# A change to a kernel

A Trainium2 kernel in raw Bass. Each change is traced through the code before it is run; then its result is given, and at the end why.

## The inputs

From the reference program:

~~~python
kernel_name = 'mk_adaln_d1_jaxref_r4_d2d41f'
~~~

The reference program's inputs, by name, type and shape:

~~~text
L0_attn_X: float32 [4, 512, 512]
L0_attn_W_in: float32 [512, 1536]
L0_attn_b_in: float32 [1536]
L0_attn_W_out: float32 [512, 512]
L0_attn_b_out: float32 [512]
L0_attn_gamma: float32 [512]
L0_attn_beta: float32 [512]
L0_ffn_W_up: float32 [512, 512]
L0_ffn_W_down: float32 [512, 512]
L0_ffn_W_gate: float32 [8, 512]
L0_ffn_W_expert: float32 [512, 512]
L0_c: float32 [4, 512]
L0_wmod: float32 [512, 3072]
~~~

## The kernel

This version passes the check below. Parts that the changes do not touch are left out, as marked.

~~~python
import concourse.bass as bass
from concourse import mybir
from contextlib import ExitStack
P = 128
B, S, D = 4, 512, 512
NT = S // P
NC = D // P
ROT = D // 4
NE = 8
NCOMP = 6
EPS = 1e-5
MIN_GATE = 0.25
IDENTITY_WEIGHT = 0.5
COL_GAMMA, COL_BETA, COL_BQ, COL_C, COL_WG = 0, NC, 2 * NC, 3 * NC, 3 * NC + NC * B
# ... lines 15 to 30 stand in the diff
    ALU = mybir.AluOpType
    ACT = mybir.ActivationFunctionType
    x_rows = X.rearrange("b (t p) d -> (b t) p d", p=P)
# ... lines 34 to 38 left out
    ctx = ExitStack()
    with ctx:
        def sb(name, shape, dt=f32):
# ... lines 42 to 50 stand in the diff
        g_hi = sb("g_hi", [P, NC, S], f32r)
        g_lo = sb("g_lo", [P, NC, S], f32r)
        xs = sb("xs", [P, B * NT * D])
        hb = sb("hb", [P, 2, NT, D])
# ... lines 55 to 57 left out
        gate_bc = sb("gate_bc", [P, B * D])
# ... lines 59 to 62 left out
        es = v_sb
        prod = sb("prod", [P, D + 2 * ROT])
        cross = sb("cross", [P, 2 * ROT])
        acc = sb("acc", [P, D + 2 * ROT])
        sc0 = prod[:, 0:D].rearrange("p (k m) -> p k m", k=NC)
        rows = v_sb[0:64, 0, :]
        mod_raw, mod_abs, mod_sign, gate_rows = (stage[:, 1, i * D:(i + 1) * D] for i in range(4))
        col = sb("col", [P, COLS])
        idn = sb("idn", [P, P])
# ... lines 72 to 93 left out
        rnm = sb("rnm", [P, 2, 2])
        wgt = sb("wgt", [P, 2])
        sqj = sb("sqj", [P, D], mybir.dt.bfloat16)
# ... lines 97 to 105 stand in the diff
        tex = sb("tex", [P, NT, 2])
        tsum = sb("tsum", [P, NT])
        trec = sb("trec", [P, NT])
        trw = sb("trw", [P, NT, 2])
        rsum = sb("rsum", [P, NT])
        ps = ctx.enter_context(nc.psum_tensor("ps", [P, 8, 512], f32))
# ... lines 112 to 122 left out
        ca_in = sem("ca_in")
        ga_in = sem("ga_in")
        gb_in = [sem(f"gb_in{b}") for b in range(B)]
# ... lines 126 to 132 stand in the diff
        sign_s, gate_s = sem("sign_s"), sem("gate_s")
        modt_ps, col_sb = sem("modt_ps"), sem("col_sb")
        t0_full = sem("t0_full")
        whi_k, whi_v = sem("whi_k"), sem("whi_v")
        whi = sem("whi")
        wlo = sem("wlo")
        wlo_q = sem("wlo_q")
        wlo_k, wlo_v = sem("wlo_k"), sem("wlo_v")
        wlo_out = sem("wlo_out")
        wlo_expert, wlo_down = sem("wlo_expert"), sem("wlo_down")
# ... lines 143 to 150 stand in the diff
        xst_s, xmv_s, xve_s, xrs_s = (sem(n) for n in ("xst_s", "xmv_s", "xve_s", "xrs_s"))
        xnm_s = sem("xnm_s")
        xn_s = sem("xn_s")
# ... lines 154 to 158 left out
        t_ps, t_full, t_his, t_los = (sem(n) for n in ("t_ps", "t_full", "t_his", "t_los"))
# ... lines 160 to 164 left out
        kprod, kcross, krot, kacc = (sem(n) for n in ("kprod", "kcross", "krot", "kacc"))
        a_ps, a_sb, ab_sb = sem("a_ps"), sem("a_sb"), sem("ab_sb")
        q_ps, q_full, q_his, q_los = (sem(n) for n in ("q_ps", "q_full", "q_his", "q_los"))
# ... lines 168 to 174 stand in the diff
        d_ps, d_y, out_s = sem("d_ps"), sem("d_y"), sem("out_s")
        eg_s = sem("eg_s")
        last_out = sem("last_out")
        out_dma = sem("out_dma")
        block = ctx.enter_context(nc.Block())
        def wait(eng, s, v):
            if v > 0:
# ... lines 182 to 187 stand in the diff
            return hb[:, g % 2, t, :]
        def kv_pair(b, t):
# ... lines 190 to 195 left out
                    return n
            return None
# ... lines 198 to 203 stand in the diff
        def _(sp):
            sp.dma_start(col[:], cols).then_inc(col_in, 16)
# ... lines 206 to 212 left out
            sp.dma_start(idn[:], ident).then_inc(ident_in, 16)
            for k in range(NC):
                for i in range(2):
                    sp.dma_start(w_raw[i][:, k * D:(k + 1) * D], w[i][:, k * D:(k + 1) * D]).then_inc(wkv_in[k][i], 16)
# ... lines 217 to 227 left out
            def load_gate_b(b):
                sp.wait_ge(x2_dve, b * 2 + 2)
                sp.wait_ge(x2_pool, b * 2 + 2)
                sp.dma_start(gate_bc[:, b * D:(b + 1) * D],
# ... lines 232 to 239 left out
            sp.wait_ge(wlo_k, NC)
            sp.dma_start(MODS[2][1], wmod[MODS[2][0]]).then_inc(wm_in[MODS[2][0]], 16)
            sp.wait_ge(wlo_v, NC)
            sp.dma_start(MODS[3][1], wmod[MODS[3][0]]).then_inc(wm_in[MODS[3][0]], 16)
            sp.dma_start(w_raw[2], w[2]).then_inc(w_in[2], 16)
# ... lines 245 to 247 left out
            sp.dma_start(w_raw[3], w[3]).then_inc(w_in[3], 16)
# ... lines 249 to 252 left out
            for b in range(B):
                sp.dma_start(gate_bc[:, b * D:(b + 1) * D],
# ... lines 255 to 258 left out
            sp.dma_start(w_raw[4], w[4]).then_inc(w_in[4], 16)
            sp.wait_ge(wlo_out, NC)
            sp.dma_start(w_raw[5], w[5]).then_inc(w_in[5], 16)
# ... lines 262 to 265 left out
            sp.wait_ge(wlo, 1)
            sp.dma_start(w_raw[6], w[6]).then_inc(w_in[6], 16)
            load_gate_b(B - 1)
            for i in range((B - 1) * NT):
                sp.wait_ge(out_s, i + 1)
                sp.dma_start(out_rows[i], xs[:, i * D:(i + 1) * D]).then_inc(out_dma, 16)
            for i, (t, part, _) in enumerate(LAST_PARTS):
                sp.wait_ge(last_out, i + 1)
                sp.dma_start(out_rows[(B - 1) * NT + t][:, part], xs[:, tok(B - 1, t)][:, part]).then_inc(out_dma, 16)
            sp.wait_ge(out_dma, ((B - 1) * NT + len(LAST_PARTS)) * 16)
        @block.gpsimd
        def _(pool):
# ... lines 278 to 284 left out
            def rstd_h(g, t0, n):
                pool.wait_ge(hve_s, g * NT + t0 + n)
# ... lines 287 to 294 stand in the diff
                    low_chunk(i, k, s)
            def low_kv(i, k):
                pool.wait_ge(whi_v if i else whi_k, k + 1)
                low_chunk(i, k, wlo_v if i else wlo_k)
            def low_q(k):
                pool.wait_ge(whi, 1)
                low_chunk(2, k, wlo_q)
            def weight(b, t):
                n = b * NT + t
                pool.wait_ge(nsq_s, n * 2 + 2)
                wait(pool, wgt_s, n - 1)
                power(rnm[:, t % 2, :], nsq[:, t % 2, :], 2, rnm_s)
                pool.wait_ge(rnm_s, n + 1)
                wait(pool, kacc, n - 1)
                nc.gpsimd.tensor_tensor(wgt[:, t % 2:t % 2 + 1], rnm[:, t % 2, 0:1], rnm[:, t % 2, 1:2],
                                        ALU.mult).then_inc(wgt_s, 1)
            def x2_out(b, t):
                pool.wait_ge(o_y, b * NT + t + 1)
                h = h_row_of(b, t)
                nc.gpsimd.tensor_tensor(h, h, gate_bc[:, b * D:(b + 1) * D], ALU.mult).then_inc(og_pool, 1)
                pool.wait_ge(og_pool, b * 2 + t - 1)
                nc.gpsimd.tensor_tensor(xs[:, tok(b, t)], xs[:, tok(b, t)], h, ALU.add).then_inc(x2_pool, 1)
            def base(g, t):
                pool.wait_ge(z_s, g * NT + t + 1)
                h = h_row_of(g, t)
                nc.gpsimd.tensor_tensor(h, h, bo_bc[:], ALU.add).then_inc(base_s, 1)
            def scale_rows(g, t):
# ... lines 322 to 326 left out
                nc.gpsimd.tensor_tensor(h_row_of(g, t), z[:, t, :], ca_bc[:], ALU.mult).then_inc(scaled_s, 1)
            def attention(b):
# ... lines 329 to 362 left out
                if b == 0:
                    pool.wait_ge(bo_in, 16)
                    pool.wait_ge(wlo_out, NC)
                    for t in range(NT):
                        base(0, t)
                if b < B - 1:
# ... lines 369 to 375 stand in the diff
            rstd_h(0, 0, 1)
            low_kv(1, 0)
# ... lines 378 to 389 left out
            low_part(6, whi, (5,) * NC, wlo_down)
# ... lines 391 to 393 left out
        def _(act):
            def split_hi(i):
                act.wait_ge(w_in[i], 16)
                if i in (4, 5):
# ... lines 398 to 404 stand in the diff
                k_rows, v_rows = ps[:, kv_pair(b, t)[0], :], v_sb[:, t % 2, :]
                for i, (src, ready) in enumerate(((k_rows, kb_s), (v_rows, kv_sb))):
                    act.wait_ge(ready, n + 1)
                    wait(act, nsq_s, n * 2 + i)
                    nc.scalar.activation(sqj[:], src, ACT.Square,
# ... lines 410 to 416 stand in the diff
                bank = ps[:, T_BANKS[t % 2], :]
                for c in range(NC):
                    part = bank[:, c * P:(c + 1) * P]
                    nc.scalar.activation(part, part, ACT.Identity, bias=col[:, COL_BETA + c:COL_BETA + c + 1],
                                         scale=col[:, COL_GAMMA + c:COL_GAMMA + c + 1]).then_inc(t0_full, 1)
                act.wait_ge(t0_full, (t + 1) * NC)
                nc.scalar.activation(t_hi[:, 0, :, t * P:(t + 1) * P], bank.rearrange("p (c s) -> p c s", c=NC),
                                     ACT.Copy).then_inc(t_his, 1)
            def x_sums(g):
                act.wait_ge(x_in, g * 16)
                for t in range(NT):
                    wait(act, xsum_s, (g - 2) * 2 * NT + t)
                    nc.scalar.activation(xjunk[:], xs[:, tok(g, t)], ACT.Identity,
                                         accum_out=xsum[:, t:t + 1]).then_inc(xsum_s, 1)
            def x_squares(g):
                act.wait_ge(xmn_s, g - 1)
                for t in range(NT):
                    act.wait_ge(xsum_s, (g - 2) * 2 * NT + NT + t)
                    nc.scalar.activation(xjunk[:], xs[:, tok(g, t)], ACT.Square, bias=xmn[:, t:t + 1],
                                         accum_out=xss[:, t:t + 1]).then_inc(xsum_s, 1)
            def normalise_x(g):
                wait(act, t_ps, g * NC)
                act.wait_ge(xnm_s, g)
                for t in range(NT):
                    nc.scalar.activation(z[:, t, :], xs[:, tok(g, t)], ACT.Identity, bias=xnm[:, t:t + 1],
                                         scale=xrs[:, t:t + 1]).then_inc(xn_s, 1)
            def normalise(g, t0, n):
                act.wait_ge(hnm_s, g * NT + t0 + n)
                if t0 == 0:
                    wait(act, t_ps, g * NC)
                for t in range(t0, t0 + n):
                    src = h_row_of(g, t) if g < B else xs[:, tok(g - B, t)]
                    nc.scalar.activation(z[:, t, :], src, ACT.Identity, bias=hnm[:, t:t + 1],
                                         scale=hrs[:, t:t + 1]).then_inc(z_s, 1)
            def t_evac(g, c):
# ... lines 452 to 454 left out
                if g >= B:
                    j = (g - B) * NC + c
                    scale, bias = cb_col[:, j:j + 1], sb_col[:, j:j + 1]
                else:
                    scale, bias = col[:, COL_GAMMA + c:COL_GAMMA + c + 1], col[:, COL_BETA + c:COL_BETA + c + 1]
                nc.scalar.activation(whole, whole, ACT.Identity, bias=bias, scale=scale).then_inc(t_full, 1)
                act.wait_ge(t_full, n + 1 - NC)
                nc.scalar.activation(t_hi[:, g % 2, c, :], whole, ACT.Copy).then_inc(t_his, 1)
            def q_evac(b, c):
                n = b * NC + c
                act.wait_ge(q_ps, n + 1)
                if c == 0:
                    act.wait_ge(ab_sb, b + 1)
                whole = ps[:, Q_BANKS[c], :]
                nc.scalar.activation(whole, whole, ACT.Identity,
                                     bias=ab_col[:, c:c + 1], scale=a_col[:, c:c + 1]).then_inc(q_full, 1)
                act.wait_ge(q_full, n + 1)
                nc.scalar.activation(g_hi[:, c, :], whole, ACT.Copy).then_inc(q_his, 1)
# ... lines 473 to 488 stand in the diff
                t0_evac(2)
                t0_evac(3)
                split_hi(2)
                norm_sums(0, 1)
                normalise(1, 0, 2)
                act.wait_ge(mod_ps, 2)
                nc.scalar.activation(mod_abs, ps[:, MOD_BANK, :], ACT.Abs, scale=2.0).then_inc(abs_s, 1)
                act.wait_ge(abs_s, 1)
                nc.scalar.activation(mod_raw, ps[:, MOD_BANK, :], ACT.Copy).then_inc(mod_row_s, 1)
                normalise(1, 2, 2)
# ... lines 499 to 508 left out
            def attention(b):
# ... lines 510 to 516 left out
                if b < B - 1:
                    normalise(b + 1, 0, 2)
                norm_sums(b, 2)
                if b < B - 1:
                    normalise(b + 1, 2, 2)
                else:
                    normalise(B, 0, NT)
# ... lines 524 to 527 left out
                    t_evac(b + 1, c)
                if b + 2 < B:
# ... lines 530 to 537 stand in the diff
            for k in range(2):
                split_hi_kv(0, k)
                split_hi_kv(1, k)
            split_hi_kv(0, 2)
            normalise(0, 0, 1)
            act.wait_ge(mod_ps, 1)
            nc.scalar.activation(rows, ps[0:64, MOD_BANK, :], ACT.Identity, bias=row_bias, scale=half[0:64, 0:1]).then_inc(mod_sb, 1)
# ... lines 545 to 547 left out
            normalise(0, 1, 1)
            split_hi_kv(1, 3)
            normalise(0, 2, 1)
            t0_evac(1)
            normalise(0, 3, 1)
            first_attention()
            for b in range(1, B):
# ... lines 555 to 575 stand in the diff
            for c in range(NC):
                q_evac(B - 1, c)
# ... lines 578 to 581 left out
        def _(dve):
            v = nc.vector
# ... lines 584 to 595 stand in the diff
                    v.bn_stats(xst[:, t, :], xs[:, tok(g, t)]).then_inc(xst_s, 1)
            def x_aggr(g):
# ... lines 598 to 601 left out
                v.tensor_scalar(xve[:], xmv[:, :, 1], EPS, None, ALU.add).then_inc(xve_s, 1)
            def x_mean(g):
                dve.wait_ge(xsum_s, (g - 2) * 2 * NT + NT)
                v.tensor_scalar(xmn[:], xsum[:], -1.0 / D, None, ALU.mult).then_inc(xmn_s, 1)
            def x_var(g):
                dve.wait_ge(xsum_s, (g - 1) * 2 * NT)
                v.tensor_scalar(xve[:], xss[:], 1.0 / D, EPS, ALU.mult, ALU.add).then_inc(xve_s, 1)
            def x_shift(g):
                dve.wait_ge(xrs_s, g + 1)
                wait(dve, xn_s, (g - 1) * NT)
                if g < 2:
                    v.scalar_tensor_tensor(xnm[:], xmv[:, :, 0], -1.0, xrs[:], ALU.mult, ALU.mult).then_inc(xnm_s, 1)
                else:
                    dve.wait_ge(xmn_s, g - 1)
                    v.tensor_tensor(xnm[:], xmn[:], xrs[:], ALU.mult).then_inc(xnm_s, 1)
            def h_row(g, t):
# ... lines 618 to 622 left out
                v.tensor_tensor(h, h, sa_bc[:], ALU.add).then_inc(h1_s, 1)
# ... lines 624 to 626 left out
            def x2_rows(g, t):
                if t == 0:
                    dve.wait_ge(x2_dve, (g - B + 1) * 2)
                    dve.wait_ge(x2_pool, (g - B + 1) * 2)
                v.bn_stats(hst[:, t, :], xs[:, tok(g - B, t)]).then_inc(hst_s, 1)
            def h_aggr(g, t0, n):
# ... lines 633 to 636 left out
                v.tensor_scalar(hve[:, t0:t0 + n], hmv[:, t0:t0 + n, 1], EPS, None, ALU.add).then_inc(hve_s, n)
            def h_shift(g, t0, n):
                dve.wait_ge(hrs_s, g * NT + t0 + n)
                v.scalar_tensor_tensor(hnm[:, t0:t0 + n], hmv[:, t0:t0 + n, 0], -1.0, hrs[:, t0:t0 + n],
                                       ALU.mult, ALU.mult).then_inc(hnm_s, n)
            def t0_split(t):
                dve.wait_ge(t_his, t + 1)
                at = slice(t * P, (t + 1) * P)
                v.tensor_tensor(t_lo[:, 0, :, at], ps[:, T_BANKS[t % 2], :].rearrange("p (c s) -> p c s", c=NC),
                                t_hi[:, 0, :, at].bitcast(f32), ALU.subtract).then_inc(t_los, 1)
            def t_split(g, c):
                dve.wait_ge(t_his, g * NC + c + 1)
                v.tensor_tensor(t_lo[:, g % 2, c, :], ps[:, T_BANKS[c % 2], :], t_hi[:, g % 2, c, :].bitcast(f32),
                                ALU.subtract).then_inc(t_los, 1)
            def kv_rows(b, t):
# ... lines 652 to 654 left out
                v.tensor_tensor(ps[:, k_bank, :], ps[:, k_bank, :], bkv_bc[:, 0, :], ALU.add).then_inc(kb_s, 1)
                wait(dve, nsq_s, (n - 1) * 2)
                v.tensor_tensor(v_sb[:, t % 2, :], ps[:, v_bank, :], bkv_bc[:, 1, :], ALU.add).then_inc(kv_sb, 1)
            def kv_products(b, t):
# ... lines 659 to 662 left out
                v.tensor_tensor(cross[:, 0:ROT], k[:, 0:ROT], val[:, ROT:2 * ROT], ALU.mult).then_inc(kcross, 1)
                v.tensor_tensor(cross[:, ROT:2 * ROT], k[:, ROT:2 * ROT], val[:, 0:ROT], ALU.mult).then_inc(kcross, 1)
                wait(dve, kacc, n)
                v.tensor_tensor(prod[:, 0:D], k, val, ALU.mult).then_inc(kprod, 1)
                dve.wait_ge(kcross, n * 2 + 2)
                v.tensor_tensor(prod[:, D + ROT:D + 2 * ROT], cross[:, 0:ROT], cross[:, ROT:2 * ROT],
                                ALU.add).then_inc(krot, 1)
                dve.wait_ge(kprod, n + 1)
                v.tensor_tensor(prod[:, D:D + ROT], prod[:, 0:ROT], prod[:, ROT:2 * ROT], ALU.subtract).then_inc(krot, 1)
                dve.wait_ge(krot, n * 3 + 2)
                v.tensor_tensor(prod[:, D:D + 2 * ROT], prod[:, D:D + 2 * ROT], rot_sb[:, t, :],
                                ALU.mult).then_inc(krot, 1)
            def kv_sum(b, t):
# ... lines 676 to 678 left out
                if t == 0:
                    wait(dve, a_ps, b)
                    v.tensor_scalar(acc[:], prod[:], wgt[:, 0:1], None, ALU.mult).then_inc(kacc, 1)
                else:
                    dve.wait_ge(kacc, n)
                    v.scalar_tensor_tensor(acc[:], prod[:], wgt[:, t % 2:t % 2 + 1], acc[:],
                                           ALU.mult, ALU.add).then_inc(kacc, 1)
            def a_pairs(b):
                dve.wait_ge(kacc, b * NT + NT)
                blocks = acc[:].rearrange("p (g i r) -> p g i r", g=3, i=2)
                v.tensor_tensor(fold, blocks[:, 0:3:2, 0, :], blocks[:, 0:3:2, 1, :], ALU.add).then_inc(afold, 1)
                dve.wait_ge(afold, b * 3 + 1)
                v.tensor_tensor(pair[:, 0, :], fold[:, 0, :], fold[:, 1, :], ALU.add).then_inc(afold, 1)
                v.tensor_tensor(pair[:, 1, :], fold[:, 0, :], fold[:, 1, :], ALU.subtract).then_inc(afold, 1)
            def a_evac(b):
                dve.wait_ge(a_ps, b + 1)
                v.tensor_scalar(a_col[:], ps[:, SUM_BANK, 0:NC], 1.0 - IDENTITY_WEIGHT, IDENTITY_WEIGHT,
                                ALU.mult, ALU.add).then_inc(a_sb, 1)
                dve.wait_ge(a_sb, b + 1)
                v.tensor_tensor(ab_col[:], a_col[:], col[:, COL_BQ:COL_BQ + NC], ALU.mult).then_inc(ab_sb, 1)
            def q_split(b, c):
                dve.wait_ge(q_his, b * NC + c + 1)
                v.tensor_tensor(g_lo[:, c, :], ps[:, Q_BANKS[c], :], g_hi[:, c, :].bitcast(f32),
                                ALU.subtract).then_inc(q_los, 1)
            def o_evac(b, t):
# ... lines 704 to 707 left out
                v.tensor_tensor(h, ps[:, O_BANKS[t], :], h, ALU.add).then_inc(o_y, 1)
            def x2_out(b, t):
# ... lines 710 to 713 left out
                v.tensor_tensor(xs[:, tok(b, t)], xs[:, tok(b, t)], h, ALU.add).then_inc(x2_dve, 1)
# ... lines 715 to 766 left out
            def attention(b):
# ... lines 768 to 779 left out
                else:
                    for t in range(NT):
                        x2_rows(B, t)
# ... lines 783 to 820 left out
            v.tensor_scalar(sc_t[:, 1, :], sc_t[:, 0, :], 1.0, None, ALU.add).then_inc(c_steps, 1)
            dve.wait_ge(c_steps, 1)
            v.reciprocal(sc_t[:, 2, :], sc_t[:, 1, :]).then_inc(c_steps, 1)
            dve.wait_ge(c_steps, 2)
            first = col[:, COL_C:COL_C + NC * B].rearrange("p (k b) -> p k b", k=NC)[:, :, 0:1]
# ... lines 826 to 834 stand in the diff
                v.bn_stats(xst[:, t, :], xs[:, tok(0, t)]).then_inc(xst_s, 1)
            x_aggr(0)
            dve.wait_ge(ca1_s, 1)
            for t in range(NT):
                v.scalar_tensor_tensor(h_row_of(0, t), xs[:, tok(0, t)], xmv[:, t, 0:1], ps[:, 2, :],
                                       ALU.subtract, ALU.mult).then_inc(scaled0_s, 1)
            def h_row0(t):
# ... lines 842 to 845 left out
                h = h_row_of(0, t)
                v.scalar_tensor_tensor(h, h, xrs[:, t:t + 1], ps[:, 3, :], ALU.mult, ALU.add).then_inc(h1_s, 1)
# ... lines 848 to 855 stand in the diff
                dve.wait_ge(sign_s, 1)
                v.scalar_tensor_tensor(gate_rows, mod_abs, 2 * MIN_GATE, mod_sign, ALU.max, ALU.mult).then_inc(gate_s, 1)
            def mod_cols():
                dve.wait_ge(modt_ps, 1)
                turned = ps[:, MODT_BANK, :].rearrange("p (c j b) -> p j b c", c=NC, j=4)
                v.tensor_scalar(cb_col[:].rearrange("p (b c) -> p b c", c=NC), turned[:, 2, 0:B, :], 1.0, None,
                                ALU.add).then_inc(col_sb, 1)
# ... lines 863 to 875 left out
            first_attention()
            dve.wait_ge(ga_in, B * 16)
# ... lines 878 to 889 stand in the diff
                                ALU.subtract).then_inc(top_s, 1)
            def routing_sum(b):
                dve.wait_ge(ex_s, b + 1)
                v.tensor_tensor(tsum[:], tex[:, :, 0], tex[:, :, 1], ALU.add).then_inc(lg_sum, 1)
                dve.wait_ge(lg_sum, b * 3 + 1)
                v.reciprocal(trec[:], tsum[:]).then_inc(lg_sum, 1)
                dve.wait_ge(lg_sum, b * 3 + 2)
                v.tensor_tensor(trw[:], tex[:], trec[:].rearrange("p (t o) -> p t o", o=1).to_broadcast([P, NT, 2]),
                                ALU.mult).then_inc(lg_sum, 1)
                dve.wait_ge(lg_sum, b * 3 + 3)
                v.tensor_tensor(rsum[:], trw[:, :, 0], trw[:, :, 1], ALU.add).then_inc(rsum_s, 1)
            def u_split(b, c):
# ... lines 902 to 953 stand in the diff
                    for i in range(len(LAST_PARTS)):
                        d_evac_last(i)
# ... lines 956 to 959 left out
            for t in range(NT):
                x2_rows(B + 1, t)
# ... lines 962 to 967 left out
        def _(pe):
            mm = nc.tensor.matmul
            def three(dst, l_hi, l_lo, r_hi, r_lo, start, stop):
                mm(dst, l_hi, r_hi, start=start, stop=False)
                mm(dst, l_hi, r_lo, start=False, stop=False)
                return mm(dst, l_lo, r_hi, start=False, stop=stop)
            def mod_first(bank, src, sems):
                for k in range(NC):
                    pe.wait_ge(sems[k], 16)
                    last = mm(ps[:, bank, :], sc0[:, k, :], src[:, k * D:(k + 1) * D], start=(k == 0), stop=(k == NC - 1))
                last.then_inc(bc_ps, 1)
            def mod_pair():
                for k in range(NC):
                    for j, src in enumerate((x_slot(2), x_slot(3))):
                        last = mm(ps[32 * j:32 * j + 32, MOD_BANK, :], sc[:, k * B:k * B + 32],
                                  src[:, k * D:(k + 1) * D], start=(k == 0), stop=(k == NC - 1),
                                  tile_position=(0, 32 * j))
                last.then_inc(mod_ps, 1)
            def mod_rest():
# ... lines 987 to 989 left out
                for k in range(NC):
                    for j in range(4):
                        last = mm(ps[32 * j:32 * j + 32, MOD_BANK, :], sc[:, k * B:k * B + 32],
                                  MODS[j][1][:, k * D:(k + 1) * D], start=(k == 0), stop=(k == NC - 1),
                                  tile_position=(0, 32 * j))
                last.then_inc(mod_ps, 1)
            def mod_turn():
                pe.wait_ge(mod_row_s, 1)
                for c in range(NC):
                    last = nc.tensor.transpose(ps[:, MODT_BANK, c * P:(c + 1) * P], mod_raw[:, c * P:(c + 1) * P], idn[:])
                last.then_inc(modt_ps, 1)
            def transposes0(t):
                pe.wait_ge(z_s, t + 1)
                wait(pe, t_los, t - 1)
                for c in range(NC):
                    last = nc.tensor.transpose(ps[:, T_BANKS[t % 2], c * P:(c + 1) * P], z[:, t, c * P:(c + 1) * P], idn[:])
                last.then_inc(t_ps, 1)
            def transposes(g, c):
                if c == 0:
                    pe.wait_ge(z_s, g * NT + NT)
                wait(pe, t_los, g * NC + c - 1)
                for t in range(NT):
                    last = nc.tensor.transpose(ps[:, T_BANKS[c % 2], t * P:(t + 1) * P], z[:, t, c * P:(c + 1) * P], idn[:])
                last.then_inc(t_ps, 1)
            def kv_tile(b, t):
# ... lines 1015 to 1018 left out
                if b > 0 and t == 2:
                    pe.wait_ge(o_y, (b - 1) * NT + NT)
                banks = kv_pair(b, t)
                for k in range(NC):
                    if b == 0 and t == 0 and k == 2:
                        transposes0(1)
                    if b == 0 and k == 0:
                        pe.wait_ge(t_los, t + 1)
                    if b > 0 and t == 0:
                        pe.wait_ge(t_los, b * NC + k + 1)
                    lo, hi = t_lo[:, b % 2, k, t * P:(t + 1) * P], t_hi[:, b % 2, k, t * P:(t + 1) * P]
# ... lines 1030 to 1040 stand in the diff
                pe.wait_ge(afold, b * 3 + 3)
                pe.wait_ge(t_los, (b + 1) * NC + 3)
                a = ps[:, SUM_BANK, :]
                mm(a[:, 0:1], pair[:, 0, :], half[:, 1:2], start=True, stop=True)
                mm(a[:, 1:2], pair[:, 1, :], half[:, 1:2], start=True, stop=True)
                mm(a[:, 2:3], acc[:, 2 * P:3 * P], half[:, 0:1], start=True, stop=True)
                mm(a[:, 3:4], acc[:, 3 * P:4 * P], half[:, 0:1], start=True, stop=True).then_inc(a_ps, 1)
            def out_rows_of(b):
                for t in range(NT):
                    for k in range(NC):
                        if t == 0:
# ... lines 1052 to 1058 stand in the diff
                if b > 0:
                    out_rows_of(b - 1)
                else:
# ... lines 1062 to 1071 left out
                for c in range(NC):
# ... lines 1073 to 1080 left out
                    if c < 2:
                        wait(pe, o_y, (b - 1) * NT + c + 1)
# ... lines 1083 to 1085 left out
                    feature_chunk(b, Q_BANKS[c], WQ, c, q_ps)
# ... lines 1087 to 1093 left out
            pe.wait_ge(c_steps, 4)
            mod_first(2, x_slot(2), ca_w)
            mod_first(3, x_slot(3), sa_w)
            mod_pair()
            pe.wait_ge(ident_in, 16)
            transposes0(0)
# ... lines 1100 to 1157 stand in the diff
                        transposes(b + B + 1, 3)
            for b in range(B):
                ffn(b)
def layout(inputs):
# ... lines 1162 to 1176 left out
    ang = (np.arange(S, dtype=np.float32)[:, None] * inv[None, :]).astype(np.float64)
# ... lines 1178 to 1187 left out
def kernel(**inputs):
# ... lines 1189 to 1195 left out
    out = nc.dram_tensor("out_0", (B, S, D), mybir.dt.float32, kind="ExternalOutput").ap()
# ... lines 1197 to 1199 left out
~~~

## The check

Each version is built for the chip and then run in the instruction-level simulator with its race detector on. The run must end, and the outputs must be finite and agree with the reference within bounds. A version can fail by a data race, a semaphore race, a deadlock, NaN or inf, wrong values, a read of memory that it has not written, or a refusal by the build. The simulator fills memory that was never written with NaN and refuses most reads of bytes that still belong to an earlier tile. The race detector takes semaphore waits and drains, with what follows from them, as order. Queue order serves between TensorE's matmuls and transposes, except in the row-tile case below; on another engine it does not order a compute instruction's write after an earlier compute instruction's read, whatever the distance. It also counts as data races, when nothing orders them, two engines on one PSUM bank and 32-partition quadrant, reads included; two matmuls from different row tiles of one tiling mode into one bank and quadrant; and two Pool instructions in which different Q7 cores both read or both write the same 16 partitions, the cores being counted from each operand's start partition. A wait on an engine's compute instruction covers its earlier compute instructions. Most reads of SBUF or PSUM bytes last written under another tensor's name are refused, padding included.

## Change 1, to the kernel above

~~~diff
--- before.py
+++ after.py
@@ -15,16 +15,17 @@
 COLS = COL_WG + NC * NE
 WK, WV, WQ, WO = range(4)
 WUP, WEXP, WDOWN = WK, WV, WQ
+W_SLOT = {WK: 0, WQ: 1, WO: 2}
 X_PAIR, Y_PAIR = (2, 3), (0, 1)
 Q_BANKS = (4, 5, 0, 1)
 O_BANKS = (4, 5, 0, 1)
 U_BANKS = (4, 5)
-E_BANKS = (2, 3, 0, 1)
+E_PAIRS = ((2, 3), (0, 1), (2, 3), (0, 1))
 MOD_BANK, MODT_BANK = 4, 5
 D_BANKS = (4, 5)
 T_BANKS = (6, 7)
 SUM_BANK = 6
-SMALL_BANK = 7
+HALF_E = D // 2 + NE // 2
 def build(nc, X, cols, ident, rot, w, wmod, brow, out):
     f32 = mybir.dt.float32
     f32r = mybir.dt.float32r
@@ -42,9 +43,10 @@
             return ctx.enter_context(nc.sbuf_tensor(name, shape, dt))
         def sem(name):
             return ctx.enter_context(nc.semaphore(name))
-        w_hi = sb("w_hi", [P, 4, NC, D], f32r)
-        w_lo = sb("w_lo", [P, 4, NC, D], f32r)
-        wg_r = sb("wg_r", [P, NC, 2 * NE], f32r)
+        w3_hi = sb("w3_hi", [P, 3, NC, D], f32r)
+        w3_lo = sb("w3_lo", [P, 3, NC, D], f32r)
+        wv_hi = sb("wv_hi", [P, NC, 2 * HALF_E], f32r)
+        wv_lo = sb("wv_lo", [P, NC, 2 * HALF_E], f32r)
         stage = sb("stage", [P, 2, NC * D])
         t_hi = sb("t_hi", [P, 2, NC, S], f32r)
         t_lo = sb("t_lo", [P, 2, NC, S], f32r)
@@ -97,9 +99,7 @@
         xjunk = sb("xjunk", [P, D], mybir.dt.bfloat16)
         a_col = sb("a_col", [P, NC])
         ab_col = sb("ab_col", [P, NC])
-        lgt = prod[0:2 * NE, 0:S]
-        lg2 = sb("lg2", [P, NT, 2 * NE])
-        sc_t = lg2[:, 0:3, :]
+        sc_t = sb("sc_t", [P, 3, NC * B])
         lg = sb("lg", [P, NT, NE])
         top8 = sb("top8", [P, NT, 8])
         tdif = sb("tdif", [P, NT, 2])
@@ -126,7 +126,6 @@
         cst = sem("cst")
         c_exp = sem("c_exp")
         c_steps = sem("c_steps")
-        wg_hi_s = sem("wg_hi_s")
         mod_ps = sem("mod_ps")
         mod_sb = sem("mod_sb")
         mod_row_s = sem("mod_row_s")
@@ -143,8 +142,7 @@
         ident_in = sem("ident_in")
         abs_s = sem("abs_s")
         gate_out = sem("gate_out")
-        lg_t = sem("lg_t")
-        lg_ps2 = sem("lg_ps2")
+        gate_hi, gate_lo = sem("gate_hi"), sem("gate_lo")
         bc_ps = sem("bc_ps")
         ca1_s = sem("ca1_s")
         afold = sem("afold")
@@ -168,7 +166,7 @@
         o_ps, o_y = sem("o_ps"), sem("o_y")
         og_dve, x2_dve = sem("og_dve"), sem("x2_dve")
         og_pool, x2_pool = sem("og_pool"), sem("x2_pool")
-        lg_ps, lg_s, top_s, ex_s, rsum_s = (sem(n) for n in ("lg_ps", "lg_s", "top_s", "ex_s", "rsum_s"))
+        lg_s, top_s, ex_s, rsum_s = (sem(n) for n in ("lg_s", "top_s", "ex_s", "rsum_s"))
         lg_sum = sem("lg_sum")
         u_ps, u_his, u_los = (sem(n) for n in ("u_ps", "u_his", "u_los"))
         e_ps, es_s = sem("e_ps"), sem("es_s")
@@ -182,6 +180,22 @@
                 eng.wait_ge(s, v)
         def tok(b, t):
             return slice((b * NT + t) * D, (b * NT + t + 1) * D)
+        def w_hi_of(r, k):
+            return wv_hi[:, k, 0:D] if r == WV else w3_hi[:, W_SLOT[r], k, :]
+        def w_lo_of(r, k):
+            return wv_lo[:, k, 0:D] if r == WV else w3_lo[:, W_SLOT[r], k, :]
+        def halves(m):
+            return m.rearrange("p (h c) -> p h c", h=2)
+        def e_cols(m, k):
+            return halves(m[:, k, :])[:, :, 0:D // 2]
+        def gate_cols(m):
+            return m[:].rearrange("p k (h c) -> p (k h) c", h=2)[:, :, D // 2:HALF_E]
+        gate_w = col[:, COL_WG:COLS].rearrange("p (k e) -> p k e", e=NE // 2)
+        def e_pair(b, t):
+            return (6, 7) if (b, t) == (0, 1) else E_PAIRS[t]
+        def e_out(b, t, part):
+            return ps[:, e_pair(b, t)[0]:e_pair(b, t)[0] + 2, part]
+        E_PART, G_PART = slice(0, D // 2), slice(D // 2, HALF_E)
         def x_slot(b):
             return xs[:, b * NT * D:(b + 1) * NT * D]
         def h_row_of(g, t):
@@ -198,6 +212,7 @@
         HALF = D // 2
         LAST_PARTS = [(0, slice(0, D), 4), (1, slice(0, D), 5), (2, slice(0, D), 6), (3, slice(0, HALF), 7), (3, slice(HALF, D), 4)]
         W_ORDER = (WK, WV, WQ, WO, WUP, WEXP, WDOWN)
+        EXP_HI = 3
         MODS = ((2, x_slot(2)), (5, gate_bc[:]), (4, stage[:, 0, :]), (3, stage[:, 1, :]))
         w_raw = (stage[:, 0, :], stage[:, 1, :], x_slot(3), stage[:, 0, :], stage[:, 1, :], stage[:, 0, :], stage[:, 1, :])
         @block.sync
@@ -287,8 +302,12 @@
                 wait(pool, z_s, g * NT)
                 nc.gpsimd.tensor_tensor(hrs[:, t0:t0 + n], hve[:, t0:t0 + n], expo[:, 0:n], ALU.pow).then_inc(hrs_s, n)
             def low_chunk(i, k, s):
-                nc.gpsimd.tensor_tensor(w_lo[:, W_ORDER[i], k, :], w_raw[i][:, k * D:(k + 1) * D],
-                                        w_hi[:, W_ORDER[i], k, :].bitcast(f32), ALU.subtract).then_inc(s, 1)
+                nc.gpsimd.tensor_tensor(w_lo_of(W_ORDER[i], k), w_raw[i][:, k * D:(k + 1) * D],
+                                        w_hi_of(W_ORDER[i], k).bitcast(f32), ALU.subtract).then_inc(s, 1)
+            def low_expert(k):
+                pool.wait_ge(whi, EXP_HI)
+                nc.gpsimd.tensor_tensor(e_cols(wv_lo, k), halves(w_raw[5][:, k * D:(k + 1) * D]),
+                                        e_cols(wv_hi, k).bitcast(f32), ALU.subtract).then_inc(wlo_expert, 1)
             def low_part(i, hi_ready, counts, s):
                 for k in range(NC):
                     pool.wait_ge(hi_ready, counts[k])
@@ -369,7 +388,10 @@
                     for t in range(NT):
                         base(b + 1, t)
                 else:
-                    low_part(5, whi, (3,) * NC, wlo_expert)
+                    pool.wait_ge(gate_hi, 1)
+                    nc.gpsimd.tensor_tensor(gate_cols(wv_lo), gate_w, gate_cols(wv_hi).bitcast(f32), ALU.subtract).then_inc(gate_lo, 1)
+                    for k in range(NC):
+                        low_expert(k)
             pool.wait_ge(cst, 3)
             rstd_x(0)
             low_kv(0, 0)
@@ -398,7 +420,12 @@
                     act.wait_ge(kv_ps, B * NT)
                 if i == 6:
                     act.wait_ge(q_ps, B * NC)
-                nc.scalar.activation(w_hi[:, W_ORDER[i]].rearrange("p k n -> p (k n)"), w_raw[i], ACT.Copy).then_inc(whi, 1)
+                if i == 5:
+                    nc.scalar.activation(wv_hi[:].rearrange("p k (h c) -> p (k h) c", h=2)[:, :, 0:D // 2],
+                                         w_raw[i].rearrange("p (k c) -> p k c", c=D // 2), ACT.Copy).then_inc(whi, 1)
+                    nc.scalar.activation(gate_cols(wv_hi), gate_w, ACT.Copy).then_inc(gate_hi, 1)
+                else:
+                    nc.scalar.activation(w3_hi[:, W_SLOT[W_ORDER[i]]].rearrange("p k n -> p (k n)"), w_raw[i], ACT.Copy).then_inc(whi, 1)
             def norm_sums(b, t):
                 n = b * NT + t
                 wait(act, rnm_s, n - 1)
@@ -410,7 +437,7 @@
                                          accum_out=nsq[:, t % 2, i:i + 1]).then_inc(nsq_s, 1)
             def split_hi_kv(i, k):
                 act.wait_ge(wkv_in[k][i], 16)
-                nc.scalar.activation(w_hi[:, W_ORDER[i], k, :], w_raw[i][:, k * D:(k + 1) * D],
+                nc.scalar.activation(w_hi_of(W_ORDER[i], k), w_raw[i][:, k * D:(k + 1) * D],
                                      ACT.Copy).then_inc(whi_v if i else whi_k, 1)
             def t0_evac(t):
                 act.wait_ge(t_ps, t + 1)
@@ -473,16 +500,14 @@
             def u_evac(b, c):
                 act.wait_ge(u_ps, b * NC + c + 1)
                 nc.scalar.activation(g_hi[:, c, :], ps[:, U_BANKS[c % 2], :], ACT.Relu).then_inc(u_his, 1)
-            def e_evac(b, t):
+            def e_logits(b, t):
                 act.wait_ge(e_ps, b * NT + t + 1)
                 if t == 0:
-                    act.wait_ge(rsum_s, b + 1)
-                if b == B - 1 and t >= 2:
-                    act.wait_ge(eg_s, 2 * (t - 2) + 2)
-                else:
-                    wait(act, d_y, (b * NT + t - 2) * 2 + 1)
-                nc.scalar.activation(es[:, t % 2, :], ps[:, E_BANKS[t], :], ACT.Copy,
-                                     scale=rsum[:, t:t + 1]).then_inc(es_s, 1)
+                    wait(act, top_s, b * 5)
+                nc.scalar.activation(lg[:, t, :].rearrange("p (h e) -> p h e", h=2), e_out(b, t, G_PART), ACT.Copy).then_inc(lg_s, 1)
+            def e_evac(b, t):
+                wait(act, d_y, (b * NT + t - 2) * 2 + 1)
+                nc.scalar.activation(halves(es[:, t % 2, :]), e_out(b, t, E_PART), ACT.Copy).then_inc(es_s, 1)
             def first_attention():
                 norm_sums(0, 0)
                 normalise_x(1)
@@ -530,8 +555,6 @@
                     normalise_x(b + 2)
             act.wait_ge(col_in, 16)
             nc.scalar.activation(sc_t[:, 0, :], col[:, COL_C:COL_C + NC * B], ACT.Exp, scale=-1.0).then_inc(c_exp, 1)
-            nc.scalar.activation(wg_r[:, :, 0:NE], col[:, COL_WG:COLS].rearrange("p (k e) -> p k e", k=NC),
-                                 ACT.Copy).then_inc(wg_hi_s, 1)
             act.wait_ge(cst, 5)
             act.wait_ge(bc_ps, 1)
             nc.scalar.activation(ps[:, 2, :], ps[:, 2, :], ACT.Identity, bias=half[:, 0:1], scale=half[:, 0:1]).then_inc(ca1_s, 1)
@@ -555,21 +578,22 @@
                 attention(b)
             def ffn(b):
                 last = b == B - 1
-                act.wait_ge(lg_ps, b + 1)
-                nc.scalar.activation(lgt, ps[0:2 * NE, SMALL_BANK, :], ACT.Copy).then_inc(lg_t, 1)
+                for t in range(2):
+                    e_logits(b, t)
+                    e_evac(b, t)
+                    if b > 0 and not last:
+                        normalise(b + B + 1, 2 * t, 2)
+                e_logits(b, 2)
+                e_logits(b, 3)
+                if b == 0:
+                    normalise(B + 1, 0, NT)
+                act.wait_ge(top_s, b * 5 + 5)
+                nc.scalar.activation(tex[:], tdif[:], ACT.Exp).then_inc(ex_s, 1)
                 for c in range(NC):
                     u_evac(b, c)
-                    if c == 1:
-                        act.wait_ge(top_s, b * 5 + 5)
-                        nc.scalar.activation(tex[:], tdif[:], ACT.Exp).then_inc(ex_s, 1)
                 if not last:
-                    normalise(b + B + 1, 0, NT)
-                for c in range(NC):
-                    if not last:
+                    for c in range(NC):
                         t_evac(b + B + 1, c)
-                    if c % 2 or last:
-                        e_evac(b, c // 2 if not last else c)
-                if not last:
                     e_evac(b, 2)
                     e_evac(b, 3)
             split_hi(4)
@@ -584,12 +608,12 @@
             def split_lo(i):
                 dve.wait_ge(whi, 4)
                 r = W_ORDER[i]
-                v.tensor_tensor(w_lo[:, r].rearrange("p k n -> p (k n)"), w_raw[i],
-                                w_hi[:, r].rearrange("p k n -> p (k n)").bitcast(f32), ALU.subtract).then_inc(wlo, 1)
+                v.tensor_tensor(w3_lo[:, W_SLOT[r]].rearrange("p k n -> p (k n)"), w_raw[i],
+                                w3_hi[:, W_SLOT[r]].rearrange("p k n -> p (k n)").bitcast(f32), ALU.subtract).then_inc(wlo, 1)
             def split_lo_out(k):
                 dve.wait_ge(whi, 2)
-                v.tensor_tensor(w_lo[:, WO, k, :], w_raw[3][:, k * D:(k + 1) * D],
-                                w_hi[:, WO, k, :].bitcast(f32), ALU.subtract).then_inc(wlo_out, 1)
+                v.tensor_tensor(w_lo_of(WO, k), w_raw[3][:, k * D:(k + 1) * D],
+                                w_hi_of(WO, k).bitcast(f32), ALU.subtract).then_inc(wlo_out, 1)
             def x_stats(g):
                 dve.wait_ge(x_in, g * 16)
                 for t in range(NT):
@@ -826,9 +850,6 @@
             v.tensor_tensor(sc0, sc_t[:, 2, :].rearrange("p (k b) -> p k b", k=NC)[:, :, 0:1].to_broadcast([P, NC, P]),
                             first.to_broadcast([P, NC, P]), ALU.mult).then_inc(c_steps, 1)
             v.tensor_tensor(sc[:, 0:NC * B], sc_t[:, 2, :], col[:, COL_C:COL_C + NC * B], ALU.mult).then_inc(c_steps, 1)
-            dve.wait_ge(wg_hi_s, 1)
-            v.tensor_tensor(wg_r[:, :, NE:2 * NE], col[:, COL_WG:COLS].rearrange("p (k e) -> p k e", k=NC),
-                            wg_r[:, :, 0:NE].bitcast(f32), ALU.subtract).then_inc(c_steps, 1)
             for t in range(NT):
                 if t % 2 == 0:
                     dve.wait_ge(x0_in[t // 2], 16)
@@ -848,8 +869,8 @@
             def split_lo_kv(i, k):
                 dve.wait_ge(whi_v if i else whi_k, k + 1)
                 dve.wait_ge(wlo_v if i else wlo_k, k)
-                v.tensor_tensor(w_lo[:, W_ORDER[i], k, :], w_raw[i][:, k * D:(k + 1) * D],
-                                w_hi[:, W_ORDER[i], k, :].bitcast(f32), ALU.subtract).then_inc(wlo_v if i else wlo_k, 1)
+                v.tensor_tensor(w_lo_of(W_ORDER[i], k), w_raw[i][:, k * D:(k + 1) * D],
+                                w_hi_of(W_ORDER[i], k).bitcast(f32), ALU.subtract).then_inc(wlo_v if i else wlo_k, 1)
             def mod_gates():
                 dve.wait_ge(mod_row_s, 1)
                 v.tensor_scalar(mod_sign, ps[:, MOD_BANK, :], 0.0, 0.5, ALU.is_ge, ALU.subtract).then_inc(sign_s, 1)
@@ -878,12 +899,8 @@
             for b in range(1, B):
                 attention(b)
             def routing(b):
-                dve.wait_ge(lg_ps2, b + 1)
-                v.tensor_copy(lg2[:], ps[:, SMALL_BANK, 0:NT * 2 * NE].rearrange("p (t e) -> p t e", t=NT)).then_inc(lg_s, 1)
-                dve.wait_ge(lg_s, b * 2 + 1)
-                v.tensor_tensor(lg[:], lg2[:, :, 0:NE], lg2[:, :, NE:2 * NE], ALU.add).then_inc(lg_s, 1)
-                dve.wait_ge(lg_s, b * 2 + 2)
                 for t in range(NT):
+                    dve.wait_ge(lg_s, b * NT + t + 1)
                     v.max(top8[:, t, :], lg[:, t, :]).then_inc(top_s, 1)
                 dve.wait_ge(top_s, b * 5 + 4)
                 v.tensor_tensor(tdif[:], top8[:, :, 0:2], top8[:, :, 0:1].to_broadcast([P, NT, 2]),
@@ -902,52 +919,61 @@
                 dve.wait_ge(u_his, b * NC + c + 1)
                 v.scalar_tensor_tensor(g_lo[:, c, :], ps[:, U_BANKS[c % 2], :], 0.0, g_hi[:, c, :].bitcast(f32),
                                        ALU.max, ALU.subtract).then_inc(u_los, 1)
+            def expert(b, t):
+                if b == B - 1 and t >= 2:
+                    return e_out(b, t, E_PART)
+                dve.wait_ge(es_s, b * NT + t + 1)
+                return halves(es[:, t % 2, :])
             def add_experts(t):
-                n = (B - 1) * NT + t
-                e, x = es[:, t % 2, :], xs[:, tok(B - 1, t)]
-                dve.wait_ge(es_s, n + 1)
-                v.tensor_tensor(e, e, gate_bc[:, (B - 1) * D:], ALU.mult).then_inc(eg_s, 1)
+                y, x = hb[:, 1, t, :], xs[:, tok(B - 1, t)]
+                v.scalar_tensor_tensor(halves(y), expert(B - 1, t), rsum[:, t:t + 1], halves(gate_bc[:, (B - 1) * D:]),
+                                       ALU.mult, ALU.mult).then_inc(eg_s, 1)
                 dve.wait_ge(eg_s, 2 * t + 1)
-                v.tensor_tensor(x, x, e, ALU.add).then_inc(eg_s, 1)
+                v.tensor_tensor(x, x, y, ALU.add).then_inc(eg_s, 1)
             def d_evac_last(i):
                 t, part, bank = LAST_PARTS[i]
                 y, x = hb[:, 0, t, part], xs[:, tok(B - 1, t)][:, part]
                 dve.wait_ge(d_ps, (B - 1) * NT + i + 1)
                 v.tensor_tensor(y, ps[:, bank, part], gate_bc[:, (B - 1) * D:][:, part], ALU.mult).then_inc(d_y, 1)
                 dve.wait_ge(d_y, (B - 1) * NT * 2 + i + 1)
+                dve.wait_ge(eg_s, 2 * t + 2)
                 v.tensor_tensor(x, x, y, ALU.add).then_inc(last_out, 1)
             def d_evac(b, t):
                 n = b * NT + t
                 y = hb[:, 0, t, :]
                 dve.wait_ge(d_ps, n + 1)
-                dve.wait_ge(es_s, n + 1)
-                v.tensor_tensor(y, ps[:, D_BANKS[t % 2], :], es[:, t % 2, :], ALU.add).then_inc(d_y, 1)
+                v.scalar_tensor_tensor(halves(y), expert(b, t), rsum[:, t:t + 1], halves(ps[:, D_BANKS[t % 2], :]),
+                                       ALU.mult, ALU.add).then_inc(d_y, 1)
                 dve.wait_ge(d_y, n * 2 + 1)
                 v.tensor_tensor(y, y, gate_bc[:, b * D:(b + 1) * D], ALU.mult).then_inc(d_y, 1)
                 dve.wait_ge(d_y, n * 2 + 2)
                 v.tensor_tensor(xs[:, tok(b, t)], xs[:, tok(b, t)], y, ALU.add).then_inc(out_s, 1)
             def ffn(b):
                 last = b == B - 1
-                for c in range(NC):
-                    u_split(b, c)
-                    if c == 0:
-                        routing(b)
-                    if 0 < b < B - 1:
-                        x2_rows(b + B + 1, c)
-                    if c == 1:
-                        routing_sum(b)
                 if 0 < b < B - 1:
+                    for t in range(NT):
+                        x2_rows(b + B + 1, t)
                     h_aggr(b + B + 1, 0, NT)
                     h_shift(b + B + 1, 0, NT)
+                routing(b)
+                routing_sum(b)
+                u_split(b, 0)
+                u_split(b, 1)
                 dve.wait_ge(gb_in[b], 16)
-                for c in range(NC):
-                    if not last:
+                dve.wait_ge(rsum_s, b + 1)
+                if last:
+                    add_experts(0)
+                    add_experts(1)
+                u_split(b, 2)
+                if last:
+                    add_experts(2)
+                    add_experts(3)
+                u_split(b, 3)
+                if not last:
+                    for c in range(NC):
                         t_split(b + B + 1, c)
                         if c % 2:
                             d_evac(b, c // 2)
-                    else:
-                        add_experts(c)
-                if not last:
                     d_evac(b, 2)
                     d_evac(b, 3)
                 else:
@@ -1030,11 +1056,11 @@
                     for bank, r, split in zip(banks, (WK, WV), (wlo_k, wlo_v)):
                         if t == 0:
                             pe.wait_ge(split, k + 1)
-                        last = three(ps[:, bank, :], hi, lo, w_hi[:, r, k, :], w_lo[:, r, k, :], k == 0, k == NC - 1)
+                        last = three(ps[:, bank, :], hi, lo, w_hi_of(r, k), w_lo_of(r, k), k == 0, k == NC - 1)
                 last.then_inc(kv_ps, 1)
             def feature_chunk(g, bank, r, c, s):
                 for k in range(NC):
-                    last = three(ps[:, bank, :], w_hi[:, r, k, c * P:(c + 1) * P], w_lo[:, r, k, c * P:(c + 1) * P],
+                    last = three(ps[:, bank, :], w_hi_of(r, k)[:, c * P:(c + 1) * P], w_lo_of(r, k)[:, c * P:(c + 1) * P],
                                  t_hi[:, g % 2, k, :], t_lo[:, g % 2, k, :], k == 0, k == NC - 1)
                 last.then_inc(s, 1)
             def a_sums(b):
@@ -1052,7 +1078,7 @@
                             pe.wait_ge(q_los, b * NC + k + 1)
                             pe.wait_ge(wlo_out, k + 1)
                         done = three(ps[:, O_BANKS[t], :], g_hi[:, k, t * P:(t + 1) * P], g_lo[:, k, t * P:(t + 1) * P],
-                                     w_hi[:, WO, k, :], w_lo[:, WO, k, :], k == 0, k == NC - 1)
+                                     w_hi_of(WO, k), w_lo_of(WO, k), k == 0, k == NC - 1)
                     done.then_inc(o_ps, 1)
             def attention(b):
                 kv_tile(b, 0)
@@ -1100,58 +1126,58 @@
             for b in range(B):
                 attention(b)
             def expert_rows(b, t):
+                if t >= 2:
+                    pe.wait_ge(lg_s, b * NT + t - 1)
+                    pe.wait_ge(es_s, b * NT + t - 1)
+                elif b > 0:
+                    pe.wait_ge(es_s, (b - 1) * NT + t + 3)
                 for k in range(NC):
+                    if t == 0:
+                        pe.wait_ge(t_los, (b + B) * NC + k + 1)
                     if b == 0 and t == 0:
                         pe.wait_ge(wlo_expert, k + 1)
-                    done = three(ps[:, E_BANKS[t], :], t_hi[:, b % 2, k, t * P:(t + 1) * P], t_lo[:, b % 2, k, t * P:(t + 1) * P],
-                                 w_hi[:, WEXP, k, :], w_lo[:, WEXP, k, :], k == 0, k == NC - 1)
+                        pe.wait_ge(gate_lo, 1)
+                    t_h, t_l = t_hi[:, b % 2, k, t * P:(t + 1) * P], t_lo[:, b % 2, k, t * P:(t + 1) * P]
+                    for h, bank in enumerate(e_pair(b, t)):
+                        at = slice(h * HALF_E, (h + 1) * HALF_E)
+                        done = three(ps[:, bank, 0:HALF_E], t_h, t_l, wv_hi[:, k, at], wv_lo[:, k, at], k == 0, k == NC - 1)
                 done.then_inc(e_ps, 1)
             def ffn(b):
                 last = b == B - 1
-                pe.wait_ge(t_los, (b + B) * NC + NC)
-                for k in range(NC):
-                    mm(ps[0:2 * NE, SMALL_BANK, :], wg_r[:, k, :], t_hi[:, b % 2, k, :], start=(k == 0), stop=False)
-                    done = mm(ps[0:NE, SMALL_BANK, :], wg_r[:, k, 0:NE], t_lo[:, b % 2, k, :], start=False, stop=(k == NC - 1))
-                done.then_inc(lg_ps, 1)
+                expert_rows(b, 0)
                 if b == 0:
-                    expert_rows(0, 0)
+                    pe.wait_ge(ab_sb, B)
                     expert_rows(0, 1)
                     out_rows_of(B - 1)
+                    pe.wait_ge(o_y, B * NT)
+                else:
+                    expert_rows(b, 1)
+                expert_rows(b, 2)
+                expert_rows(b, 3)
                 pe.wait_ge(wlo, 1)
                 for c in range(NC):
                     if c < 2:
-                        if b == 0:
-                            pe.wait_ge(o_y, (B - 1) * NT + c + 1)
                         wait(pe, d_y, (b * NT + c - 2) * 2 + 1)
                     else:
                         pe.wait_ge(u_los, b * NC + c - 1)
                     feature_chunk(b, U_BANKS[c % 2], WUP, c, u_ps)
-                    if c == 0:
-                        pe.wait_ge(lg_t, b + 1)
-                        for t in range(NT):
-                            done = nc.tensor.transpose(ps[:, SMALL_BANK, t * 2 * NE:(t + 1) * 2 * NE],
-                                                       lgt[:, t * P:(t + 1) * P], idn[0:2 * NE, 0:2 * NE])
-                        done.then_inc(lg_ps2, 1)
-                if b == 0:
-                    pe.wait_ge(o_y, B * NT)
-                for t in range(2 if b == 0 else 0, NT):
-                    expert_rows(b, t)
                 if not last:
-                    pe.wait_ge(lg_s, b * 2 + 1)
                     transposes(b + B + 1, 0)
                     transposes(b + B + 1, 1)
                 whole = [(t, slice(0, D), D_BANKS[t % 2]) for t in range(NT)]
                 for i, (t, part, bank) in enumerate(LAST_PARTS if last else whole):
                     if i < 2:
-                        pe.wait_ge(u_los, b * NC + NC)
+                        pe.wait_ge(u_los, b * NC + 3 + i)
                         pe.wait_ge(wlo_down, NC)
                     elif not last:
                         pe.wait_ge(d_y, (b * NT + t - 2) * 2 + 1)
                     elif i == 4:
                         pe.wait_ge(d_y, b * NT * 2 + 1)
                     for k in range(NC):
+                        if i == 0 and k == NC - 1:
+                            pe.wait_ge(u_los, b * NC + NC)
                         done = three(ps[:, bank, part], g_hi[:, k, t * P:(t + 1) * P], g_lo[:, k, t * P:(t + 1) * P],
-                                     w_hi[:, WDOWN, k, part], w_lo[:, WDOWN, k, part], k == 0, k == NC - 1)
+                                     w_hi_of(WDOWN, k)[:, part], w_lo_of(WDOWN, k)[:, part], k == 0, k == NC - 1)
                     done.then_inc(d_ps, 1)
                     if t == 0 and not last:
                         transposes(b + B + 1, 2)
~~~

### Trace

**Step 1. Inventory, in the diff's order.**
- Constants: W_SLOT {WK:0, WQ:1, WO:2}; E_PAIRS replace E_BANKS; SMALL_BANK goes; HALF_E = 256+4 = 260.
- Buffers: w3_hi/w3_lo [P,3,4,512], wv_hi/wv_lo [P,4,520], sc_t [P,3,16]; wg_r, lg2 and lgt go.
- Semaphores: gate_hi and gate_lo are new; wg_hi_s, lg_t, lg_ps2 and lg_ps go.
- Helpers: w_hi_of, w_lo_of, halves, e_cols, gate_cols, gate_w, e_pair, e_out.
- Pool: low_chunk renamed; low_expert and a gate low part in attention(B-1).
- ACT: split_hi(5) in two instructions; e_logits; e_evac without scale; ffn reordered.
- DVE: renamed splits; wg part and its c_steps increment removed; routing, expert, add_experts, d_evac and ffn reworked.
- PE: expert_rows writes two banks of 260 columns; logits matmuls and small transposes removed; waits moved.

**Step 2. Space.** The old weights take 32768·2 + 256 = 65792 bytes per partition. The new ones take 24576·2 + 8320·2 = 65792. sc_t takes 192 against 256 for lg2. There is no growth.

**Step 3. Column layout.** Expert columns per k are 0:256 and 260:516; gate columns are 256:260 and 516:520. Together they fill 0:520, so no matmul reads an unwritten column. `gate_w` is [P,8,4] in (k, half) order, and `gate_cols` gives [P,8,4] in the same order, from the unchanged `COL_WG` layout. `w_raw[5]` viewed with c=256 is [P,8,256], matching the target. `lg[:, t, :]` as (h e) receives experts 0..3 then 4..7. Shapes and values agree.

**Step 4. Can WEXP overwrite V weights still in use?** ACT waits `kv_ps, B * NT` before split_hi(5). Pool waits gate_hi 1 and then whi 3, both after that wait, so its writes to wv_lo follow the last V matmul too. The whi order is i=2,3,5,4,6: DVE's split_lo waits 4 and low_part(6) waits 5, so 3 is the expert split. PE waits `wlo_expert, k + 1` and `gate_lo, 1`, which also imply both hi writes. Pool's read of col follows gate_hi, after ACT's col_in wait. Each Pool operand is in SBUF.

**Step 5. The (0,1) tile in banks 6, 7.** Bank 6 held the a_sums(3) result, read by a_evac; `pe.wait_ge(ab_sb, B)` closes that. Both banks held transposes(4,c), split by DVE; expert_rows(0,0) at k=3 has waited t_los 20. The next writer, transposes(5,0), follows expert_rows(0,3) on PE, which waited lg_s 2 and es_s 2, so both ACT reads of banks 6 and 7 are over.

**Step 6. Banks 0 to 3.** Tile (0,0) takes 2,3: the last kv readers of batch 3 precede afold, which PE waited in a_sums. Tile (0,3) takes 0,1 after `o_y, B * NT`. Tile (b,2) waits lg_s 4b+1 and es_s 4b+1, tile (b,3) one more each. For b=1, tile 0 waits es_s 3 and tile 1 waits es_s 4. Is logit 2 of the old batch read by then? ACT issues both late e_logits before e_evac(0,2), and a wait covers earlier instructions of that engine. At b=3 the thresholds are 11 and 12, met in ffn(2).

**Step 7. lg, top8, tex, rsum.** e_logits(b,0) waits top_s 5b, so tdif of b-1 has finished. The first max of b waits lg_s 4b+1, which carries that, so top8 is free. ACT's Exp waits top_s 5b+5; DVE reached that tdif after waiting lg_sum 3(b-1)+3, so tex is free. trw is rewritten only after the `rsum_s, b + 1` wait of the previous ffn. rsum's readers in d_evac(b-1,3) are covered by its d_y wait. The same rsum_s wait orders the scalar read in d_evac and add_experts.

**Step 8. es.** e_evac(b,t) waits d_y (4b+t-2)·2+1: at (1,0) that is 5, the first instruction of d_evac(0,2), the last reader of es[0]. At (3,0) and (3,1) it is 21 and 23. At b=0 nothing is waited; es is v_sb. Its DVE and ACT readers in attention(3) feed kacc and afold, which PE waited before the matmul behind e_ps 1. The slot is free.

**Step 9. Last batch.** expert(3,2) reads PSUM without an e_ps wait. Routing waited lg_s 16, and e_logits(3,3) waited e_ps 16, so the bytes are complete and ACT is off those banks. LAST_PARTS uses banks 4 to 7 only. The DVE op has one PSUM tensor input, gate_bc being in SBUF. y goes to hb[:,1,t]; its last users are the x2 steps of batch 3, and x2_rows(7) waited x2_dve 8 and x2_pool 8. eg_s 2t+1 orders y before x, and eg_s 2t+2 orders d_evac_last's add. hb[:,0,t] was last read in ffn(2); later self-waits cover it.

**Step 10. d_evac and D matmuls.** scalar_tensor_tensor has es in SBUF and one D bank in PSUM, legal. `u_los, b * NC + 3` frees bank 4 (chunks 0, 2) and provides k=0..2; the k=3 matmul waits 4b+4. Bank 5 waits 4b+4. U chunks at b=0 follow o_y 16, so O banks 4 and 5 are evacuated.

**Step 11. Moved normalise.** For b=1, normalise(6,0,2) waits t_ps 24 and hnm_s 26. z was last read by transposes(5,·), counted in t_ps. h_shift(6), at the head of DVE's ffn(1), waits on Pool, whose rstd_h waits z_s 24, met by normalise(5) in ffn(0). hst and hmv were last read before many later DVE self-waits.

**Step 12. Cycle hunt.** ffn(0): E0, E1, out_rows, E2, E3 on PE; ACT needs e_ps and lets E2 and E3 go through lg_s and es_s; DVE routing needs only ACT. The o_evac calls are not printed, but the old u_split(0,0) already needed the first o_y, placing them ahead of ffn. Exp precedes u_evac on ACT, and routing_sum precedes u_split on DVE, consistently. e_evac(0,2) needs d_y 1, from d_evac(0,0), which needs es_s 1. ffn(3): add_experts(0) needs es_s 13, given before ACT's u_evac. No cycle shows.

**Step 13. Removed pieces.** c_steps now ends at 4; PE waits 4, and no printed wait asks for 5. The wg_hi_s wait ordered only an ACT write to a buffer that no longer exists. Some c_steps users may lie in unprinted lines. Ordinary transposes no longer need lg_s, as bank 7 holds no logits.

**Step 14. Weighing.** No fault is established. The riskiest new access is tile (0,1) in banks 6 and 7, closed by `pe.wait_ge(ab_sb, B)` with t_los 20; next is DVE's direct PSUM read in the last batch, closed by the lg_s wait in routing. The forecast is that the version passes; what remains is in unprinted lines.

Verdict before the run: it passes the check (chance of passing: 86 in 100).

### Result

The version passed the check. It also gave the right result on a Trainium2 chip.

## Why change 1 passed

A near version failed with a data race:

~~~text
RaceCondition: Single-core race (core 0)
READ(rsum) without proper synchronization with prior op WRITE(rsum) which is DVE instruction #482, but this READ is only synchronized with DVE instructions through #481.
Prior Instruction I-2023 : DVE TensorTensor wait:S[lg_sum]>=12 out=[dt.float32@rsum_set:[[4, 128], [1, 4]]] in=[dt.float32@trw_set:[[8, 128], [2, 4]], dt.float32@trw_set+1:[[8, 128], [2, 4]]] op=AluOpType.add  update:S[rsum_s]++1
[cut]
~~~

From that version to this one:

~~~diff
--- before.py
+++ after.py
@@ -961,4 +961,5 @@
                 u_split(b, 1)
                 dve.wait_ge(gb_in[b], 16)
+                dve.wait_ge(rsum_s, b + 1)
                 if last:
                     add_experts(0)
~~~

The easiest place to break is the scalar operand `rsum[:, t:t + 1]`. `routing_sum` writes it on DVE as its last step, and DVE itself reads it soon after, in `add_experts` or `d_evac`. Queue order does not make that read safe. The Trainium skill's VectorE page reports that a `[P,1]` statistic used as the next op's scalar is read stale on trn2 without a semaphore, and that one intervening DVE op also removes this. The checker takes waits and drains as order. `dve.wait_ge(rsum_s, b + 1)` supplies the wait.

The near version lacks only that line. Its message names the writer: the add that waits `S[lg_sum]>=12`, which is `lg_sum, b * 3 + 3` at b = 3. It is DVE #482, while the read is ordered only through #481. The reader is not named; likely it is the first `add_experts(0)` operation. Before it come `u_split(3, 0)` and `u_split(3, 1)`, whose `u_his` waits lead back to matmuls that do not depend on `rsum_s`.

For b < 3 the first reader is `d_evac`. Its `d_ps` wait follows D matmuls that waited `u_los`, an increment of DVE operations issued after the `rsum` write, so that path was ordered even without the line.

The other close places hold too: banks 6 and 7 by `pe.wait_ge(ab_sb, B)` and the `t_los` waits, and the direct PSUM read by the `lg_s` wait in `routing`.

The trace in hindsight. The forecast was right. Step 7 decided it: it named the `rsum_s` wait as what orders the scalar read in `add_experts`, which the near version's message confirms, though step 14 ranked banks 6 and 7 as riskier. Step 8 is false in "At b=0 nothing is waited": that holds for t = 0 and 1 (values -3 and -1), but `e_evac(0, 2)` waits `d_y` 1 and `e_evac(0, 3)` waits 3; step 12 has the first of these right. Step 13 is false in "bank 7 holds no logits": at b = 0 `e_pair` puts tile (0,1), its gate columns included, in banks 6 and 7, and `transposes(5, 0)` is kept behind the ACT reads by the `lg_s` and `es_s` waits in `expert_rows(0, 3)`, as step 5 says. Steps 12 and 13 rested partly on left-out lines, the `o_evac` calls and possible `c_steps` users. The pass settles both doubts for the checker: no deadlock arose and no unmet `c_steps` wait remained.

To carry over. When a change turns a small DVE result into a per-partition scalar of a later DVE instruction, look on every branch, the last batch included, for a wait that covers its writer; a path through another engine may protect one branch and not the other.
